# A change to a kernel

A Trainium2 kernel in raw Bass. Each change is traced through the code before it is run; then its result is given, and at the end why.

## The inputs

The reference program's inputs, by name, type and shape:

~~~text
x: float32 [2, 1024, 256]
ctx_768: float32 [2, 77, 192]
L0_xattn_ln1_w: float32 [256]
L0_xattn_ln1_b: float32 [256]
L0_xattn_ln2_w: float32 [192]
L0_xattn_ln2_b: float32 [192]
L0_xattn_ln3_w: float32 [256]
L0_xattn_ln3_b: float32 [256]
L0_xattn_Wq: float32 [256, 256]
L0_xattn_Wkv: float32 [192, 512]
L0_xattn_Wproj: float32 [256, 256]
L0_xattn_bproj: float32 [256]
L0_xattn_W1: float32 [256, 1024]
L0_xattn_b1: float32 [1024]
L0_xattn_W2: float32 [1024, 256]
L0_xattn_b2: float32 [256]
L1_xattn_ln1_g: float32 [256]
L1_xattn_ln1_b: float32 [256]
L1_xattn_ln2_g: float32 [256]
L1_xattn_ln2_b: float32 [256]
L1_xattn_ln3_g: float32 [256]
L1_xattn_ln3_b: float32 [256]
L1_xattn_sa_wq: float32 [256, 256]
L1_xattn_sa_bq: float32 [256]
L1_xattn_sa_wk: float32 [256, 256]
L1_xattn_sa_bk: float32 [256]
L1_xattn_sa_wv: float32 [256, 256]
L1_xattn_sa_bv: float32 [256]
L1_xattn_sa_wo: float32 [256, 256]
L1_xattn_sa_bo: float32 [256]
L1_xattn_ca_wq: float32 [256, 256]
L1_xattn_ca_bq: float32 [256]
L1_xattn_ca_wk: float32 [256, 192]
L1_xattn_ca_bk: float32 [256]
L1_xattn_ca_wv: float32 [256, 192]
L1_xattn_ca_bv: float32 [256]
L1_xattn_ca_wo: float32 [256, 256]
L1_xattn_ca_bo: float32 [256]
L1_xattn_mlp_w1: float32 [1024, 256]
L1_xattn_mlp_b1: float32 [1024]
L1_xattn_mlp_w2: float32 [256, 1024]
L1_xattn_mlp_b2: float32 [256]
~~~

## The kernel

This version passes the check below. Parts that the changes do not touch are left out, as marked.

~~~python
from contextlib import ExitStack
import concourse.bass as bass
from concourse import mybir
F32, F32R, BF16 = mybir.dt.float32, mybir.dt.float32r, mybir.dt.bfloat16
ALU, ACT, AX = mybir.AluOpType, mybir.ActivationFunctionType, mybir.AxisListType
P = 128
B, S, D, CTX, L = 2, 1024, 256, 192, 77
HEADS, HD, HID = 16, 16, 1024
T = B * S
NT = T // P
CH = 512
NC = T // CH
TPC = CH // P
CT = D // P
KT = S // P
HB = HID // P
EPS = 1e-5
SCALE = HD ** -0.5
GROUPS = 7
SK = GROUPS * HD
SKM = SK + 3
VW = 32
OW = HD + 1
CREDIT = 64
COLS, ROWS = {}, {}
# ... lines 26 to 30 left out
NCOLS = sum(w for _, w in COLS.values())
# ... lines 32 to 34 left out
NWB = 16
class Tally:
    def __init__(self, sem, start, total):
        self.sem, self.start, self.total = sem, start, total
    def at(self, n):
        return n + self.start
    @property
    def end(self):
        return self.start + self.total
def build(nc, x_d, ctx_d, w_d, wm_d, wkv_d, wck_d, wcv_d, cols_d, rows_d, out_d):
    es = ExitStack()
    with es:
        def sb(name, shape, dt):
            return es.enter_context(nc.sbuf_tensor(name, shape, dt))
        def scratch(name, n):
            return nc.dram_tensor(name, [D, 3, n], BF16, kind="Internal").ap()
# ... lines 51 to 53 left out
        X = sb("X", [P, NT, D], F32)
        WH = sb("WH", [P, NWB, 512], F32R)
        WL = sb("WL", [P, NWB, 512], F32R)
        XTH = sb("XTH", [P, 2, CT, CH], F32R)
        XTL = sb("XTL", [P, 2, CT, CH], F32R)
        XN = sb("XN", [P, 2, TPC, D], F32)
        SCR = sb("SCR", [P, 6144], F32)
        STK = sb("STK", [P, 8, T], BF16)
        V = sb("V", [P, NT, D], F32)
        VS = sb("VS", [P, 2, B, KT, VW], F32)
        OU = sb("OU", [P, NT, HEADS, OW], F32)
        KSC = sb("KSC", [P, 2, HEADS, B * L], BF16)
        VC = sb("VC", [L, 2, B, D], F32)
# ... lines 67 to 80 left out
        PS = es.enter_context(nc.psum_tensor("PS", [P, 8, 512], F32))
        XF = SCR[:, 0:2048].rearrange("p (a c n) -> p a c n", a=2, c=CT)
        RES = SCR[:, 2048:3072].rearrange("p (r n) -> p r n", r=2)
        QP = SCR[:, 3072:6144].bitcast(BF16).rearrange("p (s t n) -> p s t n", s=4, t=3)
        GF = SCR[:, 2048:3072].rearrange("p (r n) -> p r n", r=2)
        PT = SCR[:, 0:4096].rearrange("p (s n) -> p s n", s=2)
        OS = SCR[:, 4096:5120].rearrange("p (s n) -> p s n", s=2)
        RAW = STK[:, :, :].rearrange("p s n -> p (s n)").bitcast(F32).rearrange("p (b n) -> p b n", b=NWB)
        Vf = V[:, :, :].rearrange("p t c -> p (t c)")
        WCA = Vf[:, 0:1024].rearrange("p (l n) -> p l n", l=2)
        WCB = Vf[0:CTX - P, 1024:2048].rearrange("p (l n) -> p l n", l=2)
        OUf = OU[:, :, :, :].rearrange("p t h w -> p (t h w)")
        CX = OUf[0:L, 0:384].rearrange("p (b c) -> p b c", b=B)
        CN = OUf[0:L, 384:768].rearrange("p (b c) -> p b c", b=B)
        YT = OUf[:, 768:768 + 4 * B * L].rearrange("p (k n) -> p k n", k=4)
        KR = OUf[:, 1408:1408 + 4 * B * L].rearrange("p (k n) -> p k n", k=4)
        KP = OUf[:, 2048:2048 + 6 * B * L].bitcast(BF16).rearrange("p (k t n) -> p k t n", k=4, t=3)
        def whl(w, blk, ct, off, n):
            return w[:, blk, ct * D + off:ct * D + off + n]
        def w1(w, ct, h):
            f = ct * HID + h * P
            return w[:, WB_W1 + f // 512, f % 512:f % 512 + P]
        def w2(w, h):
            f = h * D
            return w[:, WB_W2 + f // 512, f % 512:f % 512 + D]
        def col(name, i):
            return colv[:, COLS[name][0] + i:COLS[name][0] + i + 1]
        def row(name):
            return rowv[:, ROWS[name], :]
        sems, starts = {}, {}
        def stage(**totals):
            out = {}
            for name, total in totals.items():
                if name not in sems:
                    sems[name] = es.enter_context(nc.semaphore(name))
                    starts[name] = CREDIT
                out[name] = Tally(sems[name], starts[name], total)
                starts[name] += total
            return out
        ld = {n: es.enter_context(nc.semaphore("ld_" + n)) for n in ("x", "ctx", "wq", "w", "wc", "vec", "mlp1")}
        s_const = es.enter_context(nc.semaphore("s_const"))
        s_const2 = es.enter_context(nc.semaphore("s_const2"))
        s_credit = es.enter_context(nc.semaphore("s_credit"))
        s_passed = es.enter_context(nc.semaphore("s_passed"))
        s_out = es.enter_context(nc.semaphore("s_out"))
        W_SPLIT = dict(w_high=0, w_low=0)
        def split_stage(blocks):
            return stage(w_high=blocks, w_low=blocks)
        def front(nout, qk):
            t = dict(bn=NT, bn2=NT if qk else 0, rs=2 if qk else 0, xn=NT, tr=NC * CT, xf=NC * CT, xh=NC * CT, xl=NC * CT,
                     mm=nout * NC, ev=nout * NC)
            if qk:
                t |= dict(part1=qk * NC, part2=qk * NC, part3=qk * NC)
                t |= {f"stored{s}": 16 * qk * NC // 4 for s in range(4)}
            else:
                t |= dict(xr=NT)
            return stage(**t)
        def mlp():
            return stage(bn=NT, bn2=NT, rs=NC, xn=NT, tr=NC * CT, xf=NC * CT, xh=NC * CT, xl=NC * CT,
                         m1=HB * NC, gelu=HB * NC, gh=HB * NC, gl=HB * NC, m2=(HB - 1) * NC, ev=NT, acc=NT, xr=NT)
        def attention(keys_steps, loads, groups):
            n = HEADS
            return stage(stack0=loads * n // 2, stack1=loads * n // 2, smax=groups * n, maxed=groups * n,
                         msplit=5 * n, mtr=n, mrow=n, mdma0=8 * n, mdma1=8 * n,
                         st=4 * keys_steps * n, exped=4 * keys_steps * n, vs=n, pv=4 * keys_steps * n,
                         os=n, otr=n, ou=n)
        cx = stage(c_bn=2, c_bn2=2, c_rs=1, c_n=2, c_tr=4, c_yt=4, c_mm=8, c_p1=4, c_r=4, c_p2=4, c_p3=4,
                   c_v=4, c_store=16 * 4, c_stack=16 * 14)
        sp0 = split_stage(NWB)
        A0 = front(2, 2)
        C0 = attention(1, 32, 2)
        P0 = front(4, 0)
        M0 = mlp()
        A1 = front(8, 4)
        sp1 = split_stage(8)
        ones_set = stage(ones_rows=1)
        C1 = attention(KT, 80, NT)
        P1 = front(4, 0)
        A2 = front(2, 2)
        C2 = attention(1, 32, 2)
        P2 = front(4, 0)
        M1 = mlp()
        def join(eng, st, names):
            for name in names.split():
                eng.wait_ge(st[name].sem, st[name].end)
        ALL_A = "xn tr xf xh xl mm ev part1 part2 part3 stored0 stored1 stored2 stored3"
        ALL_P = "xn tr xf xh xl mm ev xr"
        ALL_M = "xn tr xf xh xl m1 gelu gh gl m2 ev xr"
        ALL_C = "stack0 stack1 smax maxed msplit mtr mrow mdma0 mdma1 st exped vs pv os otr ou"
        def wait(eng, tally, n):
            eng.wait_ge(tally.sem, tally.at(n))
        def wait_apart(eng, tally, n):
            eng.wait_ge(tally.sem, tally.at(n))
            eng.sem_inc(s_passed, 1)
        def pe_transposes(pe, st, c, a):
            wait(pe, st["xn"], 4 * c + 4)
            for ct in range(CT):
                wait(pe, st["xf"], 2 * c + ct - 3 if a is not None else 2 * c + ct - 1)
                s = a or 0
                for t in range(TPC):
                    last = nc.tensor.transpose(PS[:, 2 * s + ct, t * P:(t + 1) * P],
                                               XN[:, s, t, ct * P:(ct + 1) * P], identf[:])
                last.then_inc(st["tr"].sem, 1)
        def split_mm(out, pairs):
            n = len(pairs)
            for k, (lh, ll, rh, rl) in enumerate(pairs):
                nc.tensor.matmul(out, lh, rh, start=(k == 0), stop=False)
                nc.tensor.matmul(out, ll, rh, start=False, stop=False)
                last = nc.tensor.matmul(out, lh, rl, start=False, stop=(k == n - 1))
            return last
        def pe_front(pe, st, tform, tokform, nout):
            with pe.Fori(0, 2) as p:
                for a in range(2):
                    pe_transposes(pe, st, 2 * p + a, a)
                for a in range(2):
                    c = 2 * p + a
                    wait(pe, st["xl"], 2 * c + 2)
                    o = 0
                    for blk, m in tform:
                        wait(pe, st["ev"], nout * c + o - 3)
                        split_mm(PS[:, 4 + (nout * a + o) % 4, :],
                                 [(whl(WH, blk, ct, m * P, P), whl(WL, blk, ct, m * P, P),
                                   XTH[:, a, ct, :], XTL[:, a, ct, :]) for ct in range(CT)]
                                 ).then_inc(st["mm"].sem, 1)
                        o += 1
                    for blk in tokform:
                        for t in range(TPC):
                            wait(pe, st["ev"], nout * c + o - 3)
                            split_mm(PS[:, 4 + (nout * a + o) % 4, 0:D],
                                     [(XTH[:, a, ct, t * P:(t + 1) * P], XTL[:, a, ct, t * P:(t + 1) * P],
                                       whl(WH, blk, ct, 0, D), whl(WL, blk, ct, 0, D)) for ct in range(CT)]
                                     ).then_inc(st["mm"].sem, 1)
                            o += 1
        def pe_mlp(pe, st):
            def m1(c, h):
                wait(pe, st["gelu"], 8 * c + h - 1)
                split_mm(PS[:, 2 + h % 2, :], [(w1(WH, ct, h), w1(WL, ct, h), XTH[:, 0, ct, :], XTL[:, 0, ct, :])
                                               for ct in range(CT)]).then_inc(st["m1"].sem, 1)
            def m2(c, h):
                wait(pe, st["gh"], 8 * c + h + 1)
                for t in range(TPC):
                    if h == 0:
                        wait(pe, st["ev"], 4 * c + t - 3)
                    g = XTH[:, 1, h % 2, t * P:(t + 1) * P]
                    nc.tensor.matmul(PS[:, 4 + t, 0:D], g, w2(WH, h), start=(h == 0), stop=False)
                    nc.tensor.matmul(PS[:, 4 + t, 0:D], g, w2(WL, h), start=False, stop=False)
                wait(pe, st["gl"], 8 * c + h + 1)
                for t in range(TPC):
                    mm = nc.tensor.matmul(PS[:, 4 + t, 0:D], XTL[:, 1, h % 2, t * P:(t + 1) * P], w2(WH, h),
                                          start=False, stop=(h == HB - 1))
                    if h == HB - 1:
                        mm.then_inc(st["acc"].sem, 1)
                    elif t == TPC - 1:
                        mm.then_inc(st["m2"].sem, 1)
            def chunk(c, last):
                wait(pe, st["xl"], 2 * c + 2)
                m1(c, 0)
                for h in range(1, HB):
                    m1(c, h)
                    if h < HB - 1:
                        m2(c, h - 1)
                if not last:
                    pe_transposes(pe, st, c + 1, None)
                m2(c, HB - 2)
                m2(c, HB - 1)
            pe_transposes(pe, st, 0, None)
            with pe.Fori(0, NC - 1) as c:
                chunk(c, False)
            chunk(NC - 1, True)
        def pe_mrow(pe, st, h, par, out):
            wait(pe, st["msplit"], 5 * h + 5)
            wait(pe, st["mrow"], h)
            wait_apart(pe, st["ou"], out)
            nc.tensor.transpose(PS[0:3 * NT, 7, 0:P // 2].bitcast(BF16), nparts[:, par, :], identb[:]
                                ).then_inc(st["mtr"].sem, 1)
        def pe_ot(pe, st, h, par):
            wait(pe, st["os"], h + 1)
            wait(pe, st["ou"], h)
            for i in range(TPC):
                last = nc.tensor.transpose(PS[:, 7, i * P:(i + 1) * P], OS[:, par, i * P:(i + 1) * P], identf[:])
            last.then_inc(st["otr"].sem, 1)
        def pe_cross(pe, st, layer):
            def smax(h, par, g):
                if g == 0:
                    wait(pe, st[f"stack{par}"], 32 * half_of(h, par) + 32)
                wait(pe, st["maxed"], 2 * h + g - 1)
                for i in range(8):
                    tile = 8 * g + i
                    b = g
                    last = nc.tensor.matmul(PS[:, 2 * g + i // 4, (i % 4) * P:(i % 4) * P + L],
                                            STK[0:SK, h % 8, tile * P:(tile + 1) * P],
                                            KSC[0:SK, layer, h, b * L:(b + 1) * L], start=True, stop=True)
                last.then_inc(st["smax"].sem, 1)
            def score(h, par, j):
                if j == 0:
                    wait(pe, st[f"mdma{par}"], 16 * half_of(h, par) + 16)
                wait(pe, st["exped"], 4 * h + j - 1)
                b = j // 2
                nc.tensor.matmul(PS[0:L, 4 + j % 2, :], KSC[0:SKM, layer, h, b * L:(b + 1) * L],
                                 STK[0:SKM, h % 8, j * CH:(j + 1) * CH], start=True, stop=True
                                 ).then_inc(st["st"].sem, 1)
            def values(h, par, j):
                if j == 0:
                    wait(pe, st["vs"], h + 1)
                    wait(pe, st["os"], h)
                wait(pe, st["exped"], 4 * h + j + 1)
                nc.tensor.matmul(PS[32 * j:32 * j + VW, 6, :], VS[0:L, par, j // 2, 0, :],
                                 PT[0:L, par, j * CH:(j + 1) * CH], start=True, stop=True
                                 ).then_inc(st["pv"].sem, 1)
            def unit(u, par, on):
                for g in range(2):
                    if on(0):
                        smax(u, par, g)
                    for j in (2 * g, 2 * g + 1):
                        if on(4):
                            score(u - 4, par, j)
                        if on(5):
                            values(u - 5, 1 - par, j)
                    if g == 0 and on(2):
                        pe_mrow(pe, st, u - 2, par, u - 6)
                if on(6):
                    wait(pe, st["mrow"], heads_until(u - 1))
                    pe_ot(pe, st, u - 6, par)
            pipeline(unit)
        def heads_until(n):
            return min(n, HEADS) if isinstance(n, int) else n
        def half_of(h, par):
            return (h - par) // 2
        def pipeline(unit, first=0, last=HEADS + 8):
            for u in range(first, last):
                unit(u, u % 2, lambda k, u=u: 0 <= u - k < HEADS)
        def self_lag(s, lag):
            g = s - lag
            return -(g // KT), g % KT
        def pipeline_self(eng, unit):
            for u in range(2):
                unit(u, u % 4, lambda k, u=u: 0 <= u - k < HEADS)
            with eng.Fori(0, 3) as i:
                for k in range(2, 6):
                    unit(4 * i + k, k % 4, lambda k: True)
            for u in range(14, HEADS + 3):
                unit(u, u % 4, lambda k, u=u: 0 <= u - k < HEADS)
        SELF_STEP = [(dict(m="max", s="score", v="values")[w[0]], int(w[1]))
                     for w in "m0 m1 s0 s1 v0 v1 v2 v3 s2 m2 m3 s3".split()]
        def pe_self(pe, st):
            def smax(h, m, i, n):
                if i == 0 and n == 0:
                    wait(pe, st[f"stack{m % 2}"], 80 * half_of(h, m % 2) + 80)
                if n == 0:
                    wait(pe, st["maxed"], 16 * h + i - 1)
                b = i // KT
                mm = nc.tensor.matmul(PS[:, 2 * (i % 2) + n, :], STK[0:SK, m, i * P:(i + 1) * P],
                                      STK[0:SK, m + 4, b * S + n * CH:b * S + (n + 1) * CH],
                                      start=True, stop=True)
                if n == 1:
                    mm.then_inc(st["smax"].sem, 1)
            def score(h, m, kt, j):
                if kt == 0 and j == 0:
                    wait(pe, st[f"mdma{m % 2}"], 16 * half_of(h, m % 2) + 16)
                wait(pe, st["exped"], 32 * h + 4 * kt + j - 1)
                b = j // 2
                nc.tensor.matmul(PS[:, 4 + j % 2, :], STK[0:SKM, m + 4, b * S + kt * P:b * S + (kt + 1) * P],
                                 STK[0:SKM, m, j * CH:(j + 1) * CH], start=True, stop=True
                                 ).then_inc(st["st"].sem, 1)
            def values(h, par, kt, j):
                if kt == 0 and j == 0:
                    wait(pe, st["vs"], h + 1)
                    wait(pe, st["os"], h)
                wait(pe, st["exped"], 32 * h + 4 * kt + j + 1)
                nc.tensor.matmul(PS[32 * j:32 * j + VW, 6, :], VS[:, par, j // 2, kt, :],
                                 PT[:, kt % 2, j * CH:(j + 1) * CH], start=(kt == 0), stop=(kt == KT - 1)
                                 ).then_inc(st["pv"].sem, 1)
            def unit(u, m, on):
                par = m % 2
                for s in range(KT):
                    if s == 2 and on(1):
                        pe_mrow(pe, st, u - 1, 1 - par, u - 2)
                    back, kt = self_lag(s, 12)
                    vback, vkt = self_lag(s, 13)
                    for what, j in SELF_STEP:
                        if what == "max" and on(0):
                            smax(u, m, 2 * s + j // 2, j % 2)
                        if what == "score" and on(back):
                            score(u - back, (m - back) % 4, kt, j)
                        if what == "values" and on(vback):
                            values(u - vback, (m - vback) % 2, vkt, j)
                    if s == 6 and on(2):
                        wait(pe, st["mrow"], heads_until(u))
                        pe_ot(pe, st, u - 2, par)
            pipeline_self(pe, unit)
        def act_xf(act, st, c, a, w, b):
            s = a or 0
            for ct in range(CT):
                wait(act, st["tr"], 2 * c + ct + 1)
                wait(act, st["xl"], 2 * c + ct - 3 if a is not None else 2 * c + ct - 1)
                if w is None:
                    i = nc.scalar.copy(XF[:, s, ct, :], PS[:, 2 * s + ct, :])
                else:
                    i = nc.scalar.activation(XF[:, s, ct, :], PS[:, 2 * s + ct, :], ACT.Identity,
                                             scale=col(w, ct), bias=col(b, ct))
                i.then_inc(st["xf"].sem, 1)
        def act_front(act, st, w, b, biases, nout):
            qk = len(biases)
            with act.Fori(0, 2) as p:
                for a in range(2):
                    act_xf(act, st, 2 * p + a, a, w, b)
                for a in range(2):
                    c = 2 * p + a
                    for o, (name, m) in enumerate(biases):
                        slot = (qk * a + o) % 4
                        wait(act, st["mm"], nout * c + o + 1)
                        wait(act, st[f"stored{slot}"], (qk * 2 // 4) * 16 * p + 16 * ((qk * a + o) // 4))
                        nc.scalar.activation(QP[:, slot, 0, :], PS[:, 4 + (nout * a + o) % 4, :], ACT.Identity,
                                             bias=col(name, m)).then_inc(st["part1"].sem, 1)
        def act_mlp(act, st, w, b, b1):
            def chunk(c, last):
                for h in range(HB):
                    wait(act, st["m1"], 8 * c + h + 1)
                    wait(act, st["gl"], 8 * c + h - 1)
                    nc.scalar.activation(GF[:, h % 2, :], PS[:, 2 + h % 2, :], ACT.Gelu, bias=col(b1, h)
                                         ).then_inc(st["gelu"].sem, 1)
                if not last:
                    act_xf(act, st, c + 1, None, w, b)
            act_xf(act, st, 0, None, w, b)
            with act.Fori(0, NC - 1) as c:
                chunk(c, False)
            chunk(NC - 1, True)
        def out_view(h):
            return OU[:, :, h, :].rearrange("p (j i) w -> p j i w", i=TPC)
        BACK = PS[:, 7, :].rearrange("p (i j w) -> p j i w", i=TPC, j=4)[:, :, :, 0:OW]
        def act_cross(act, st):
            def unit(u, par, on):
                if on(7):
                    wait(act, st["otr"], u - 6)
                    nc.scalar.copy(out_view(u - 7), BACK).then_inc(st["ou"].sem, 1)
                if on(4):
                    h = u - 4
                    for j in range(4):
                        wait(act, st["st"], 4 * h + j + 1)
                        wait(act, st["pv"], 4 * h + j - 7)
                        nc.scalar.activation(PT[0:L, par, j * CH:(j + 1) * CH], PS[0:L, 4 + j % 2, :], ACT.Exp,
                                             scale=SCALE).then_inc(st["exped"].sem, 1)
            pipeline(unit)
        def act_self(act, st):
            def unit(u, m, on):
                par = m % 2
                for s in range(KT):
                    if s == 5 and on(2):
                        wait(act, st["pv"], 32 * (u - 2) + 32)
                        wait(act, st["otr"], u - 3)
                        nc.scalar.copy(OS[:, par, :], PS[:, 6, :]).then_inc(st["os"].sem, 1)
                    if s == 7 and on(2):
                        wait(act, st["otr"], u - 1)
                        nc.scalar.copy(out_view(u - 2), BACK).then_inc(st["ou"].sem, 1)
                    back, kt = self_lag(s, 12)
                    if on(back):
                        g = KT * (u - back) + kt
                        for j in range(4):
                            wait(act, st["st"], 4 * g + j + 1)
                            wait(act, st["pv"], 4 * g + j - 7)
                            nc.scalar.activation(PT[:, kt % 2, j * CH:(j + 1) * CH], PS[:, 4 + j % 2, :], ACT.Exp,
                                                 scale=SCALE).then_inc(st["exped"].sem, 1)
            pipeline_self(act, unit)
        def dve_stats(dve, st, c, s0):
            for t in range(TPC):
                nc.vector.bn_stats(bst[:, s0 + t, :], X[:, 4 * c + t, :]).then_inc(st["bn"].sem, 1)
            for t in range(TPC):
                wait_apart(dve, st["bn"], 4 * c + t + 1)
                nc.vector.bn_aggr(mv[:, s0 + t, :], bst[:, s0 + t, :]).then_inc(st["bn2"].sem, 1)
        def dve_norm(dve, st, c, a, s0):
            for t in range(TPC):
                nc.vector.tensor_scalar(XN[:, a, t, :], X[:, 4 * c + t, :], mv[:, s0 + t, 0:1],
                                        rstd[:, s0 + t:s0 + t + 1], ALU.subtract, ALU.mult
                                        ).then_inc(st["xn"].sem, 1)
        def dve_xl(dve, st, c, s):
            for ct in range(CT):
                wait(dve, st["xh"], 2 * c + ct + 1)
                nc.vector.tensor_tensor(XTL[:, s, ct, :], XF[:, s, ct, :], XTH[:, s, ct, :].bitcast(F32),
                                        ALU.subtract).then_inc(st["xl"].sem, 1)
        def dve_front(dve, st, norm, biases, tok, nout):
            qk = len(biases)
            with dve.Fori(0, 2) as p:
                if norm == "ln":
                    for a in range(2):
                        dve_stats(dve, st, 2 * p + a, 4 * a)
                    wait(dve, st["rs"], p + 1)
                for a in range(2):
                    c = 2 * p + a
                    wait(dve, st["tr"], 2 * c - 2)
                    if norm == "ln":
                        dve_norm(dve, st, c, a, 4 * a)
                    else:
                        ou = OU[:, bass.ds(4 * c, TPC), :, :]
                        nc.vector.reciprocal(rsum[:, a, :].rearrange("p (t h) -> p t h", t=TPC),
                                             ou[:, :, :, HD]).then_inc(st["bn"].sem, 4)
                        wait(dve, st["bn"], 4 * c + 4)
                        for t in range(TPC):
                            nc.vector.tensor_tensor(
                                XN[:, a, t, :].rearrange("p (h d) -> p h d", h=HEADS),
                                OU[:, 4 * c + t, :, 0:HD],
                                rsum[:, a, t * HEADS:(t + 1) * HEADS].rearrange("p (h o) -> p h o", o=1)
                                .to_broadcast([P, HEADS, HD]), ALU.mult).then_inc(st["xn"].sem, 1)
                for a in range(2):
                    dve_xl(dve, st, 2 * p + a, a)
                for a in range(2):
                    c = 2 * p + a
                    for o, (name, m) in enumerate(biases):
                        k = qk * c + o
                        wait(dve, st["part1"], k + 1)
                        wait(dve, st["part3"], k - 1)
                        nc.vector.scalar_tensor_tensor(RES[:, o % 2, :], PS[:, 4 + (nout * a + o) % 4, :],
                                                       col(name, m), QP[:, (qk * a + o) % 4, 0, :],
                                                       ALU.add, ALU.subtract).then_inc(st["ev"].sem, 1)
                    for t in range(TPC if tok else 0):
                        o = qk + t
                        wait(dve, st["mm"], nout * c + o + 1)
                        ps = PS[:, 4 + (nout * a + o) % 4, 0:D]
                        if tok == "v":
                            nc.vector.tensor_tensor(V[:, 4 * c + t, :], ps, row("sa_bv"), ALU.add
                                                    ).then_inc(st["ev"].sem, 1)
                        else:
                            nc.vector.tensor_tensor(X[:, 4 * c + t, :], ps, X[:, 4 * c + t, :], ALU.add
                                                    ).then_inc(st["ev"].sem, 1)
        def dve_mlp(dve, st):
            def chunk(c, last):
                for h in range(HB):
                    wait(dve, st["gh"], 8 * c + h + 1)
                    nc.vector.tensor_tensor(XTL[:, 1, h % 2, :], GF[:, h % 2, :], XTH[:, 1, h % 2, :].bitcast(F32),
                                            ALU.subtract).then_inc(st["gl"].sem, 1)
                    if h == 2 and not last:
                        dve_stats(dve, st, c + 1, 0)
                    if h == 5 and not last:
                        wait(dve, st["rs"], c + 2)
                        wait(dve, st["tr"], 2 * c + 2)
                        dve_norm(dve, st, c + 1, 0, 0)
                if not last:
                    dve_xl(dve, st, c + 1, 0)
                for t in range(TPC):
                    wait(dve, st["acc"], 4 * c + t + 1)
                    nc.vector.tensor_tensor(X[:, 4 * c + t, :], PS[:, 4 + t, 0:D], X[:, 4 * c + t, :], ALU.add
                                            ).then_inc(st["ev"].sem, 1)
            dve_stats(dve, st, 0, 0)
            wait(dve, st["rs"], 1)
            dve_norm(dve, st, 0, 0, 0)
            dve_xl(dve, st, 0, 0)
            with dve.Fori(0, NC - 1) as c:
                chunk(c, False)
            chunk(NC - 1, True)
        def dve_mrow(dve, st, h, par):
            wait(dve, st["mtr"], h + 1)
            wait(dve, st[f"mdma{par}"], 16 * half_of(h, par))
            nc.vector.tensor_copy(nrow[:, par, :], PS[0:3 * NT, 7, 0:P // 2].bitcast(BF16)
                                  ).then_inc(st["mrow"].sem, 1)
        def dve_cross(dve, st):
            def unit(u, par, on):
                if on(6):
                    wait(dve, st["pv"], 4 * (u - 5))
                    wait(dve, st["otr"], u - 7)
                    nc.vector.tensor_copy(OS[:, par, :], PS[:, 6, :]).then_inc(st["os"].sem, 1)
                for g in range(2):
                    if on(0):
                        wait(dve, st["smax"], 2 * u + g + 1)
                        if g == 0:
                            wait(dve, st["msplit"], 5 * (u - 1))
                        nc.vector.tensor_reduce(
                            nmax[:, par, 8 * g:8 * g + 8],
                            PS[:, 2 * g:2 * g + 2, :].rearrange("p k (i n) -> p (k i) n", i=4)[:, :, 0:L],
                            AX.X, ALU.max, negate=True).then_inc(st["maxed"].sem, 1)
                    if g == 0 and on(2):
                        dve_mrow(dve, st, u - 2, par)
            pipeline(unit)
        def dve_self(dve, st):
            def unit(u, m, on):
                par = m % 2
                for s in range(KT):
                    if s == 2 and on(1):
                        dve_mrow(dve, st, u - 1, 1 - par)
                    if on(0):
                        for i in (2 * s, 2 * s + 1):
                            wait(dve, st["smax"], 16 * u + i + 1)
                            if i == 0:
                                wait(dve, st["msplit"], 5 * (u - 1))
                            nc.vector.tensor_reduce(nmax[:, par, i:i + 1], PS[:, 2 * (i % 2):2 * (i % 2) + 2, :],
                                                    AX.XY, ALU.max, negate=True).then_inc(st["maxed"].sem, 1)
            pipeline_self(dve, unit)
        def pool_copy(out, in_):
            return nc.gpsimd.tensor_scalar(out, in_, 1.0, 0.0, ALU.mult, ALU.add)
        def pool_rstd(pool, st, n_stats, n_rs, width):
            wait_apart(pool, st["bn2"], n_stats)
            nc.gpsimd.tensor_scalar(var_eps[:, 0:width], mv[:, 0:width, 1], EPS, 1.0, ALU.add, ALU.mult
                                    ).then_inc(s_var, 1)
            return n_rs
        s_var = es.enter_context(nc.semaphore("s_var"))
        var_count = [0]
        def pool_front(pool, st, norm, qk, tok, nout, vbase):
            with pool.Fori(0, 2) as p:
                if norm == "ln":
                    pool_rstd(pool, st, 8 * p + 8, p, 8)
                    pool.wait_ge(s_var, p + vbase + 1)
                    pool.sem_inc(s_passed, 1)
                    nc.gpsimd.tensor_tensor(rstd[:], var_eps[:], half[:], ALU.pow).then_inc(st["rs"].sem, 1)
                for a in range(2):
                    c = 2 * p + a
                    for ct in range(CT):
                        wait_apart(pool, st["xf"], 2 * c + ct + 1)
                        wait_apart(pool, st["mm"], nout * (c - 1))
                        pool_copy(XTH[:, a, ct, :], XF[:, a, ct, :]).then_inc(st["xh"].sem, 1)
                for a in range(2):
                    c = 2 * p + a
                    for o in range(qk):
                        k, slot = qk * c + o, (qk * a + o) % 4
                        wait_apart(pool, st["ev"], nout * c + o + 1)
                        pool_copy(QP[:, slot, 1, :], RES[:, o % 2, :]).then_inc(st["part2"].sem, 1)
                        wait_apart(pool, st["part2"], k + 1)
                        nc.gpsimd.tensor_tensor(QP[:, slot, 2, :], RES[:, o % 2, :], QP[:, slot, 1, :],
                                                ALU.subtract).then_inc(st["part3"].sem, 1)
                    if tok and tok != "v":
                        for t in range(TPC):
                            wait_apart(pool, st["ev"], nout * c + t + 1)
                            nc.gpsimd.tensor_tensor(X[:, 4 * c + t, :], X[:, 4 * c + t, :], row(tok), ALU.add
                                                    ).then_inc(st["xr"].sem, 1)
        def pool_mlp(pool, st, b2, vbase):
            def norm(c, n):
                pool_rstd(pool, st, 4 * c + 4, c, 4)
                pool.wait_ge(s_var, c + vbase + 1)
                pool.sem_inc(s_passed, 1)
                nc.gpsimd.tensor_tensor(rstd[:, 0:4], var_eps[:, 0:4], half[:, 0:4], ALU.pow
                                        ).then_inc(st["rs"].sem, 1)
            def xh(c):
                for ct in range(CT):
                    wait_apart(pool, st["xf"], 2 * c + ct + 1)
                    wait_apart(pool, st["m1"], 8 * c)
                    pool_copy(XTH[:, 0, ct, :], XF[:, 0, ct, :]).then_inc(st["xh"].sem, 1)
            def chunk(c, last):
                for h in range(HB):
                    wait_apart(pool, st["gelu"], 8 * c + h + 1)
                    if h < 2:
                        wait_apart(pool, st["acc"], 4 * c)
                    else:
                        wait_apart(pool, st["m2"], 7 * c + h - 1)
                    pool_copy(XTH[:, 1, h % 2, :], GF[:, h % 2, :]).then_inc(st["gh"].sem, 1)
                    if h == 3 and not last:
                        norm(c + 1, 4)
                if not last:
                    xh(c + 1)
                for t in range(TPC):
                    wait_apart(pool, st["ev"], 4 * c + t + 1)
                    nc.gpsimd.tensor_tensor(X[:, 4 * c + t, :], X[:, 4 * c + t, :], row(b2), ALU.add
                                            ).then_inc(st["xr"].sem, 1)
            norm(0, 4)
            xh(0)
            with pool.Fori(0, NC - 1) as c:
                chunk(c, False)
            chunk(NC - 1, True)
        def pool_msplit(pool, st, h, par, ngroups):
# ... lines 636 to 647 left out
        def pool_cross(pool, st, layer):
            def unit(u, par, on):
                if on(4):
                    h = u - 4
                    wait_apart(pool, st["pv"], 4 * (h - 1))
                    nc.gpsimd.tensor_copy(VS[0:L, par, :, 0, 0:HD], VC[:, layer, :, bass.ds(h * HD, HD)]
                                          ).then_inc(st["vs"].sem, 1)
                if on(0):
                    pool_msplit(pool, st, u, par, 2)
            pipeline(unit)
        def pool_self(pool, st):
            Vv = V[:, :, :].rearrange("p (b k) c -> p b k c", b=B)
            def unit(u, m, on):
                par = m % 2
                if on(1):
                    h = u - 1
                    wait_apart(pool, st["pv"], 32 * (h - 1))
                    nc.gpsimd.tensor_copy(VS[:, 1 - par, :, :, 0:HD], Vv[:, :, :, bass.ds(h * HD, HD)]
                                          ).then_inc(st["vs"].sem, 1)
                if on(0):
                    pool_msplit(pool, st, u, par, NT)
            pipeline_self(pool, unit)
        def sp_store_parts(sp, st, dests, nout):
            qk = len(dests)
            with sp.Fori(0, 2) as p:
                for a in range(2):
                    c = 2 * p + a
                    for o, (dst, m) in enumerate(dests):
                        slot = (qk * a + o) % 4
                        wait(sp, st["part3"], qk * c + o + 1)
                        sp.dma_start(dst[m * P:(m + 1) * P, :, bass.ds(c * CH, CH)],
                                     QP[:, slot, :, :]).then_inc(st[f"stored{slot}"].sem, 16)
        def load_q(sp, st, h, par, slot, src):
            parts = src[bass.ds(h * HD, HD), :, :].rearrange("(g d) t n -> g (d t) n", g=1)
            sp.dma_start(STK[0:96, slot, :], parts.to_broadcast([2, 48, T])).then_inc(st[f"stack{par}"].sem, 16)
            sp.dma_start(STK[96:SK, slot, :], src[bass.ds(h * HD, HD), 0, :]).then_inc(st[f"stack{par}"].sem, 16)
        def load_k(sp, st, h, par, slot, src):
            for g in range(2):
                sp.dma_start(STK[48 * g:48 * g + 48, slot, :], src[bass.ds(h * HD, HD), g:g + 1, :]
                             .to_broadcast([HD, 3, T])).then_inc(st[f"stack{par}"].sem, 16)
            sp.dma_start(STK[96:SK, slot, :], src[bass.ds(h * HD, HD), 2, :]).then_inc(st[f"stack{par}"].sem, 16)
        def store_mrow(sp, st, h, par, slot):
            wait(sp, st["mrow"], h + 1)
            sp.dma_start(STK[SK:SKM, slot, :],
                         nrow[:, par, :]
                         ).then_inc(st[f"mdma{par}"].sem, 16)
        def sp_cross(sp, st, src):
            def load(h, par):
                wait(sp, st["st"], 4 * (h - 7))
                wait(sp, st[f"stack{par}"], 32 * half_of(h, par))
                load_q(sp, st, h, par, h % 8, src)
            def unit(u, par, on):
                if on(2):
                    store_mrow(sp, st, u - 2, par, (u - 2) % 8)
                if on(-4):
                    load(u + 4, par)
# ... lines 704 to 707 left out
            def load(h, m):
                par = m % 2
                wait(sp, st["st"], 32 * (h - 3))
                wait(sp, st[f"stack{par}"], 80 * half_of(h, par))
                load_q(sp, st, h, par, m, q_parts[1])
                load_k(sp, st, h, par, m + 4, k_parts)
            def unit(u, m, on):
                if on(1):
                    store_mrow(sp, st, u - 1, (m + 1) % 2, (m - 1) % 4)
                if on(-2):
                    load(u + 2, (m + 2) % 4)
# ... lines 719 to 884 left out
            def split_low(st, n, blk):
                wait(dve, st["w_high"], n + 1)
                raw = RAW[:, blk if st is sp0 else blk - WB_W1, :]
                nc.vector.tensor_tensor(WL[:, blk, :], raw, WH[:, blk, :].bitcast(F32), ALU.subtract
                                        ).then_inc(st["w_low"].sem, 1)
# ... lines 890 to 936 left out
        def _(pool):
# ... lines 938 to 966 left out
            pool_mlp(pool, M0, "l0_b2", 3)
            join(pool, M0, "m1 acc")
            join(pool, C0, ALL_C)
            pool_front(pool, A1, "ln", 4, "v", 8, 7)
# ... lines 971 to 986 left out
def kernel(**inputs):
# ... lines 988 to 992 left out
    def square(w):
        k, n = w.shape
        return w.reshape(k // P, P, n).transpose(1, 0, 2).reshape(P, -1, 512)
# ... lines 996 to 1018 left out
    args = [nc.dram_tensor(k, v.shape, mybir.dt.from_np(v.dtype), kind="ExternalInput").ap()
            for k, v in arrays.items()]
    out = nc.dram_tensor("out", (B, S, D), F32, kind="ExternalOutput").ap()
# ... lines 1022 to 1025 left out
~~~

## The check

Each version is built for the chip and then run in the instruction-level simulator with its race detector on. The run must end, and the outputs must be finite and agree with the reference within bounds. A version can fail by a data race, a semaphore race, a deadlock, NaN or inf, wrong values, a read of memory that it has not written, or a refusal by the build. The simulator fills memory that was never written with NaN and refuses most reads of bytes that still belong to an earlier tile.

## Change 1, to the kernel above

~~~diff
--- before.py
+++ after.py
@@ -355,8 +355,8 @@
                 for s in range(KT):
                     if s == 2 and on(1):
                         pe_mrow(pe, st, u - 1, 1 - par, u - 2)
-                    back, kt = self_lag(s, 12)
-                    vback, vkt = self_lag(s, 13)
+                    back, kt = self_lag(s, 11)
+                    vback, vkt = self_lag(s, 12)
                     for what, j in SELF_STEP:
                         if what == "max" and on(0):
                             smax(u, m, 2 * s + j // 2, j % 2)
@@ -432,7 +432,7 @@
                     if s == 7 and on(2):
                         wait(act, st["otr"], u - 1)
                         nc.scalar.copy(out_view(u - 2), BACK).then_inc(st["ou"].sem, 1)
-                    back, kt = self_lag(s, 12)
+                    back, kt = self_lag(s, 11)
                     if on(back):
                         g = KT * (u - back) + kt
                         for j in range(4):
~~~

### Trace

1. The diff.
- Hunk 1, `pe_self.unit`: score lag 12→11, values lag 13→12. Touches banks 4, 5, 6, `PT`, `VS`, `STK` slots, and `st`, `exped`, `pv`, `vs`, `os`, `mdma0/1`, `mrow`, `otr`, `ou`.
- Hunk 2, `act_self.unit`: exp lag 12→11. Touches `PT`, banks 4, 5, `st`, `pv`, `exped`.
No shape, operand or buffer is new.

2. Run `self_lag` with KT=8.
- Lag 11: s=0..2 give g=-11..-9, back 2, kt 5,6,7; s=3..7 give back 1, kt 0..4.
- Lag 12 (values): s=0..3 give vback 2, vkt 4..7; s=4..7 give vback 1, vkt 0..3.
Before, values of head u-1 began at s=5 and head u-2 ended at s=4. Now head u-2 ends at s=3 and head u-1 begins at s=4.

3. Coverage. Unit 0 has no score. Unit 1 scores head 0 at kt 0..4, unit 2 at kt 5..7. Inside `Fori`, units 2..13, back is 1 or 2 and heads are 0..12. Head 15 finishes in unit 17, within `range(14, HEADS + 3)`. Each head keeps 32 increments of `st`, `exped`, `pv`, so totals hold.

4. Score start. `score(u-1, kt 0, j 0)` at s=3 waits `mdma` at `16 * half_of(h, m % 2) + 16`. Can it be met? `pe_mrow` for head u-1 is issued at s=2; `dve_mrow` runs at DVE's s=2 after `mtr` h+1; `store_mrow(sp, st, u - 1, ...)` waits `mrow` h+1 and is first in SP's unit u. SP's previous load, of head u+1, waits `st` 32(u-2), reached at s=2 of unit u-1. The chain needs nothing PE issues after s=2, so it completes, with a longer stall. The SP prologue of `sp_self` and `pool_msplit` are left out.

5. Values start. `values` at `kt == 0 and j == 0` does `wait(pe, st["vs"], h + 1)` and `wait(pe, st["os"], h)`. For h=u-1, `vs` comes from `pool_self` after `pv` 32(u-2), long since reached. `os` at u-1 requires the copy `nc.scalar.copy(OS[:, par, :], PS[:, 6, :])` of head u-2, which ACT issues at `s == 5` of unit u. PE now makes this wait at s=4. Does ACT reach s=5 without PE passing it?

6. ACT at s=4, unit u: back 1, kt 1, g=8(u-1)+1. For j=0..3 it waits `st` at 4g+j+1, i.e. scores s0..s3 of PE's step 4. `SELF_STEP` order is `m0 m1 s0 s1 v0 v1 v2 v3 s2 m2 m3 s3`. PE issues s0, s1, then blocks at v0 on `os`. s2 comes after v0..v3. ACT's exp j=2 waits `st` 4g+3, the increment of s2, and the OS copy stands behind it in ACT's program. PE waits on ACT's copy, and ACT waits on PE's s2: a cycle. In the passing code v0 of kt 0 sat at s=5, where the copy is the first thing ACT does, after all s=4 exps, whose scores PE had issued.

7. Real numbers. Unit 1: h=0, wait `os` at 0, already at `start`; passes. Unit 2 (first `Fori` trip, k=2): s=4, values h=1, vkt 0. PE waits `os` at start+1. Scores so far: head 0 gave 32, head 1 kt 0 gave 4, kt 1 s0, s1 gave 2, so `st` is 38. ACT g=9: j=0 needs 37, j=1 needs 38, j=2 needs 39. `st` stays 38 and `os` stays start+0, as only that copy raises it in this stage. Both stop for ever, on every schedule.

8. Any fault earlier than unit 2, s=4? The score/values distance stays one step, so the `exped` and `pv` waits keep their relation: score g waits `exped` 4g+j-1 (bank 4+j%2 freed by exp j-2), exp g waits `pv` 4g+j-7 (PT slot of g-2 read), values waits `exped` 4g+j+1. Check for a cycle in a step: s0 needs exp (g-1, j 2), scored in the previous step; v3 of g-1 needs exp (g-1, 3), scored by the previous s3. Closed. Bank 6 for head 0 starts at unit 1, s=4, after `vs` 1, and its first reader is the blocked copy. Score's reads of `STK[0:SKM, m]` remain behind the `mdma` wait. Bank 7 use (`pe_mrow` at s=2, `pe_ot` at s=6) did not move; `pe_mrow` in unit 2 waits `ou` 0 and `mrow` 1.

9. Weighing. No race arises before the stall, and the cycle between `wait(pe, st["os"], h)` at s=4 and ACT's `st` wait for s2 is certain in unit 2 of the self-attention stage. The run is expected to deadlock there.

Verdict before the run: it deadlocks (chance of passing: 2 in 100).

### Result

The version deadlocked.

~~~text
DeadlockException: Deadlock detected!
simulate(): machine quiescent with 6 timeline(s) still parked — deadlock:
  Core 0: PE waits for ACT, ACT waits for PE.
  The program has branches, so an instruction said to be still to come may never run.
  Core 0: PE is stuck at I-2819 (EventSemaphore, just before kernel.py:350): os (Sem158) is 80 and must be >= 81. ACT I-6859 (TensorCopy, kernel.py:431) would add 1, but comes 7 instructions after I-6841, where ACT is stuck; 23 more instructions would add to it.
  Core 0: ACT is stuck at I-6841 (RegisterAlu, just before kernel.py:441): st (Sem154) is 166 and must be >= 167. PE I-2642 (Matmult, kernel.py:342) adds 1 on each pass of its loop, and PE is stuck in that loop at I-2819; 299 more instructions would add to it.
  Core 0: SP is stuck at I-458 (DMACopy, kernel.py:691): mrow (Sem151) is 82 and must be >= 83. DVE I-9891 (TensorCopy, kernel.py:532) adds 1 on each pass of its loop, and DVE is stuck in that loop at I-9915; 22 more instructions would add to it.
  Core 0: DVE is stuck at I-9915 (TensorReduce, kernel.py:563): smax (Sem147) is 137 and must be >= 138. PE I-2636 (Matmult, kernel.py:332) adds 1 on each pass of its loop, and PE is stuck in that loop at I-2819; 127 more instructions would add to it.
  Core 0: PL is stuck at I-12393 (EventSemaphore, just before kernel.py:567): maxed (Sem148) is 137 and must be >= 144. DVE I-9868 (TensorReduce, kernel.py:563) adds 1 on each pass of its loop, and DVE is stuck in that loop at I-9915; 127 more instructions would add to it.
~~~

## Trying a fix

Steps 5 to 7 found this fault. With `os` starting at 80, PE needs 81, head 0's OS copy. With `st` starting at 128, 166 is 38 scores, and ACT needs 167, the s2 score. The copy must precede ACT's s=4 exps.

~~~diff
--- before.py
+++ after.py
@@ -426,5 +426,5 @@
                 par = m % 2
                 for s in range(KT):
-                    if s == 5 and on(2):
+                    if s == 4 and on(2):
                         wait(act, st["pv"], 32 * (u - 2) + 32)
                         wait(act, st["otr"], u - 3)
~~~

At s=4 the copy waits for `pv` 32(u-2)+32, which PE reaches at s=3, before its `os` wait. The needed `otr` u-3 is from the previous unit. Bank 6 and `OS` keep their guards, and `pe_ot` stays at s=6. The remaining risk is an earlier score start at s=3 resting on the `mdma` chain, with `pool_msplit` and the SP prologue partly unseen; that weighs little. Chance of passing: 92 in 100.

The patched version passed the check.

The pass confirms that the copy at `s == 4` breaks the cycle and that the earlier score start at s=3 holds; no chip ran it. The patch cures the fault, keeps both lags and gives up no part of the change. "The copy must precede ACT's s=4 exps" is too strong: before the third is enough, or `s2` and `s3` could go before `v0` in `SELF_STEP`. "The needed `otr` u-3 is from the previous unit" is false: `pe_ot` of head u-4 gives it in unit u-2.

## Why change 1 failed

The rule comes from the code: each engine's waits run in program order, so a wait may stand only where the other engine can reach the matching increment without work that comes after that wait.

In the kernel before the change, values lag 13 put the `os` wait at s=5. There the copy came first on ACT, and PE had already issued all s=4 scores.

A chip would hang too: the Trainium skill, "Debugging Trainium Hangs", names unsatisfiable semaphore waits as a cause of hangs.

The trace in hindsight. Step 6 decided it, and step 7's counts agree with the message once the starts of the tallies are added.

Step 4 rested on left-out lines, the `sp_self` prologue and `pool_msplit`, for the `msplit` and `mdma` chain. The failing run settled this up to the stall, since scores of head 1 had been issued and that `mdma` wait was met. The patched version keeps the same score lag and ran to its end, so the chain also holds in the later units. It bears out step 3's coverage of those units as well, and no second fault showed behind the stall.

To carry over. When a lag in a hand-scheduled pipeline moves a wait to an earlier step, find the step at which the other engine issues the matching increment. Then check that every wait ahead of that increment can be met without any instruction that comes after the moved wait. If not, the increment can be moved ahead of the wait that cannot be met, or the work which meets that wait can be moved ahead of the moved wait, provided that what is moved has its own waits met there.
